# A change to a kernel

A Trainium2 kernel in raw Bass. Each change is traced through the code before it is run; then its result is given, and at the end why.

## The inputs

From the reference program:

~~~python
kernel_name = 'mk_recurrent_d1_jaxref_r8_98e8c6'
~~~

The reference program's inputs, by name, type and shape:

~~~text
L0_attn_hidden_states: float32 [8, 512, 128]
L0_attn_in_proj_w: float32 [512, 128]
L0_attn_conv_w: float32 [256, 32, 4]
L0_attn_conv_b: float32 [256]
L0_attn_ln_g: float32 [256]
L0_attn_ln_b: float32 [256]
L0_attn_fc_w: float32 [128, 256]
L0_attn_fc_b: float32 [128]
L0_attn_cproj_w: float32 [256, 128]
L0_attn_cproj_b: float32 [256]
L0_attn_out_w: float32 [128, 256]
L0_ffn_ln1_w: float32 [128]
L0_ffn_ln1_b: float32 [128]
L0_ffn_w_qkv: float32 [128, 384]
L0_ffn_w_proj: float32 [128, 128]
L0_ffn_ln2_w: float32 [128]
L0_ffn_ln2_b: float32 [128]
L0_ffn_gate_w: float32 [128, 8]
L0_ffn_gate_b: float32 [8]
L0_ffn_w1: float32 [8, 128, 512]
L0_ffn_w2: float32 [8, 512, 128]
~~~

## The kernel

This version passes the check below. Parts that the changes do not touch are left out, as marked.

~~~python
from contextlib import ExitStack
import numpy as np
import concourse.bass as bass
from concourse import mybir
F32 = mybir.dt.float32
FR = mybir.dt.float32r
BF16 = mybir.dt.bfloat16
I32 = mybir.dt.int32
U32 = mybir.dt.uint32
ALU = mybir.AluOpType
ACT = mybir.ActivationFunctionType
AX = mybir.AxisListType
P = 128
EPS = 1e-5
NB, L, D = 8, 512, 128
NT = L // P
CI = 256
NC = CI // P
TAPS = 4
H = 16
DK = D // H
HG = 4
NG = H // HG
PADL = TAPS - 1
NE = 8
HID = 512
NHC = HID // P
SCALE = float(DK) ** -0.5
ROW = 4 * D + 1
SEG = NB * L + 2 * P
TILE = 2 * P
N_TILES = NB * L // TILE + NE
# ... lines 33 to 39 stand in the diff
     ln1_w, ln1_b, w_qkv, w_proj, ln2_w, ln2_b, gate_w, gate_b, w_exp,
     ident_in, ones_pattern, expert_rank, segment_start, token_no, before, tile_no, tile_edges) = ins
    x_v = x.rearrange("b (t p) d -> b p t d", p=P)
# ... lines 43 to 46 left out
    with ExitStack() as ctx:
# ... lines 48 to 51 left out
        ps = ctx.enter_context(nc.psum_tensor("ps", [P, 8, 512], F32))
        prob = sb("prob", [P, 2 * HG, NT, L])
        blk_sb = prob[:, 7, 0:2, :].rearrange("p a n -> p (a n)").rearrange("p (j c n) -> p j c n", j=TAPS, c=NC)
# ... lines 55 to 57 left out
        ident = sb("ident", [P, P])
# ... lines 59 to 68 left out
        wqkv_sb = sb("wqkv_sb", [P, 3 * D])
        wproj_sb = sb("wproj_sb", [P, D])
        ln2w_sb = sb("ln2w_sb", [P, 1])
        ln2b_sb = sb("ln2b_sb", [P, 1])
        gw_sb = sb("gw_sb", [P, NE])
# ... lines 74 to 81 left out
        before_bf = sb("before_bf", [P, P], BF16)
        ones_bf = sb("ones_bf", [P, P], BF16)
        ones = sb("ones", [P, P])
# ... lines 85 to 91 left out
        s_bias = sb("s_bias", [P, 1])
# ... lines 93 to 102 left out
        xn1T = sb("xn1T", [P, L])
        qk_hl = sb("qk_hl", [P, 4, L], FR)
        q_st = sb("q_st", [P, NG, L], FR)
        k_one = sb("k_one", [P, H, L], FR)
        v_sb = sb("v_sb", [P, NT, H, 32])
# ... lines 108 to 116 left out
        h_rs = sb("h_rs", [P, NT])
        diag = sb("diag", [P, NT, P])
        rbc = sb("rbc", [P, L])
        zr = sb("zr", [P, L])
        zb = sb("zb", [P, L])
        tz = sb("tz", [P, L])
        s1 = sb("s1", [P, L])
        sT = sb("sT", [P, L])
        mx = sb("mx", [P, NG, NT, HG])
# ... lines 126 to 133 left out
        xn2 = row[:, :, 0:D]
        x2 = row[:, :, D:2 * D]
        s_tok = row[:, :, 2 * D:3 * D]
# ... lines 137 to 143 left out
        x3T = sb("x3T", [P, L])
        lg = sb("lg", [P, NT, NE])
# ... lines 146 to 149 left out
        hot = sb("hot", [P, NT, NE], BF16)
# ... lines 151 to 154 left out
        slot = sb("slot", [P, NT], U32)
# ... lines 156 to 205 left out
        S = {n: sem(n) for n in names}
# ... lines 207 to 209 left out
        stacked = [sem(f"stacked{half}") for half in range(2)]
        c_placed = [sem(f"c_placed{g}") for g in range(NG)]
        weights = [(ident[:], ident_in), (w_h_sb, w_h), (w_gT_sb[:], w_gT), (blk_sb, conv_blk), (cb_sb[:], conv_b),
                   (lng_sb[:], ln_g), (lnb_sb[:], ln_b), (fcT_sb[:], fcT), (fcb_sb[:], fc_b), (cproj_sb, cproj),
                   (cpb_sb[:], cproj_b), (outT_sb[:], outT), (ln1w_sb[:], ln1_w), (ln1b_sb[:], ln1_b), (wqkv_sb[:], w_qkv),
                   (wproj_sb[:], w_proj), (ln2w_sb[:], ln2_w), (ln2b_sb[:], ln2_b), (gw_sb[:], gate_w), (gb_sb[:], gate_b),
# ... lines 216 to 220 left out
        def expert_tiles(eng, step):
            for r in range(BUFS):
                step(r, r, True, False)
            with eng.Fori(1, PASSES - 1) as n:
                for r in range(BUFS):
                    step(n * BUFS + r, r, False, False)
            for r in range(BUFS):
# ... lines 228 to 233 stand in the diff
            with eng.Fori(2, NB - 1) as b:
                body(b, False, False, False)
            body(NB - 1, False, False, True)
        with nc.Block() as block:
            @block.sync
            def _(sp):
# ... lines 240 to 245 left out
                def spill_qk(b, first):
                    sp.wait_ge(S["qk_split"], 2 * b + 2)
                    sp.dma_start(qk_dram, qk_hl[:].bitcast(F32)).then_inc(S["qk_spilled"], 16)
                def stack_qk(b, first, half):
# ... lines 250 to 252 left out
                    else:
                        part(sp)
                        sp.wait_ge(S["e_done"], H * NT * (b - 1) + H * NT // 2 * (half + 1))
                    groups = slice(half * NG // 2, (half + 1) * NG // 2)
                    for copy, (q_piece, k_piece) in enumerate(((0, 2), (1, 2), (0, 3))):
                        rows = slice(32 * copy, 32 * copy + 32)
                        src = qk_dram[:, q_piece, :].rearrange("(g r) n -> r g n", g=NG)[:, groups, :]
                        sp.dma_start(q_st[rows, groups, :].bitcast(F32), src).then_inc(stacked[half], 16)
                        for j in range(HG):
# ... lines 262 to 264 left out
                            sp.dma_start(dst.bitcast(F32), src).then_inc(stacked[half], 16)
# ... lines 266 to 268 left out
                def body(b, first, second, last):
# ... lines 270 to 272 left out
                    if not first:
                        sp.wait_ge(S["scattered"], 64 * b)
                    sp.dma_start(x_row, x_v[b]).then_inc(S["xrow_loaded"], 16)
                    for g in range(NG):
                        sp.wait_ge(S["crow_ready"], NG * b + g + 1)
                        sp.dma_start(q_st[C_ROW:C_ROW + 2 * HG, g, :].bitcast(F32),
                                     crow[:].bitcast(F32)).then_inc(c_placed[g], 16)
                    if not last:
                        for half in range(2):
                            sp.wait_ge(stacked[half], 240 * b + 240)
# ... lines 283 to 285 left out
                sp.wait_ge(S["scattered"], 64 * NB)
                sp.wait_ge(S["tiles_ready"], 3)
                sp.wait_ge(S["pad_set"], 2)
                for e in range(NE):
                    at = sp.value_load(pad_row[0:1, e:e + 1], min_val=0, max_val=NE * SEG - TILE)
# ... lines 291 to 307 left out
            def _(pe):
                mm = nc.tensor.matmul
                tr = nc.tensor.transpose
                pe.wait_ge(S["wts_loaded"], 16 * len(weights))
                pe.wait_ge(S["setup_dve"], 3)
# ... lines 313 to 322 left out
                for c in range(NC):
                    mm(ps[:, 4, 0:1], outT_sb[:, c, :], cpb_sb[:, c:c + 1], start=(c == 0), stop=(c == NC - 1))
                for c in range(NC):
                    last = mm(ps[:, 5, 0:D], cproj_sb[:, c, :], outT_sb[:, c, :], start=(c == 0), stop=(c == NC - 1))
                last.then_inc(S["setup_pe"], 1)
                def p_transpose(b):
                    pe.wait_ge(S["xn_ready"], b + 1)
                    for t in range(NT):
                        last = tr(ps[:, 0, t * P:(t + 1) * P], xn[:, t, :], ident[:])
                    last.then_inc(S["xT_done"], 1)
                    for t in range(NT):
                        last = tr(ps[:, 1, t * P:(t + 1) * P], xn1[:, t, :], ident[:])
                    last.then_inc(S["xT_done"], 1)
                def p_qk(b):
                    pe.wait_ge(S["xn1T_ready"], b + 1)
# ... lines 338 to 358 stand in the diff
                    pe.wait_ge(S["sq_ready"], 2 * b + 2)
                    for c in range(NC):
                        mm(ps[0:32, 4, :], ones[:, 0:32], hm[:, c, :], start=(c == 0), stop=(c == NC - 1),
                           skip_group_check=True)
                        last = mm(ps[32:64, 4, :], ones[:, 0:32], sq[:, c, :], start=(c == 0), stop=(c == NC - 1),
                                  skip_group_check=True)
                    last.then_inc(S["sums_done"], 1)
                def a_stat_transpose(b):
                    pe.wait_ge(S["srow_ready"], b + 1)
                    part(pe)
                    for t in range(NT):
                        last = tr(ps[:, 5, t * 64:(t + 1) * 64], srow[:, t * P:(t + 1) * P], ident[0:64, 0:64])
                    last.then_inc(S["statT_done"], 1)
                def a_z(b):
                    for c in range(NC):
                        last = mm(ps[:, 6, :], fcc[:, c, :], hm[:, c, :], start=(c == 0), stop=(c == NC - 1))
# ... lines 375 to 381 stand in the diff
                        mm(ps[:, 7, :], outT_sb[:, c, :], hm[:, c, :], start=(c == 0), stop=False)
                    pe.wait_ge(S["s1_ready"], b + 1)
                    mm(ps[:, 7, :], w_so[:], s1[:], start=False, stop=True).then_inc(S["sT_done"], 1)
                def a_s_transpose(b):
                    pe.wait_ge(S["sT_ready"], b + 1)
                    pe.wait_ge(S["zr_ready"], b + 1)
# ... lines 388 to 403 stand in the diff
                    for t in range(NT):
                        last = tr(ps[0:2 * HG, 7, t * P:(t + 1) * P], negc[:, g, t, :].bitcast(F32), ident[:])
                    last.then_inc(S["cT_done"], 1)
                def e_step(b, first, g, k):
                    n = g * HG * NT + k
                    if not (first and n < 2):
                        pe.wait_ge(S["exp_done"], H * NT * b + n - 1)
                    mt = k % NT
                    mm(ps[:, 4 + n % 2, :], k_one[:, g * HG + k // NT, mt * P:(mt + 1) * P], q_st[:, g, :],
                       start=True, stop=True).then_inc(S["e_done"], 1)
                def pv(b, g, mt):
                    if mt == 0:
                        pe.wait_ge(S["exp_done"], H * NT * b + HG * NT * (g + 1))
# ... lines 417 to 424 left out
                def y_transpose(b, g):
# ... lines 426 to 428 left out
                    for t in range(NT):
                        last = tr(ps[:, 7, t * P:(t + 1) * P], yraw[:, t * P:(t + 1) * P], ident[:])
                    last.then_inc(S["yT_done"], 1)
                def f_y(b):
                    pe.wait_ge(S["ynorm_ready"], NG * b + NG)
                    for t in range(NT):
                        last = tr(ps[:, 2, t * P:(t + 1) * P], ytok[:, t].rearrange("p g j d -> p (g j d)"), ident[:])
                    last.then_inc(S["ytT_done"], 1)
                def f_proj(b):
                    pe.wait_ge(S["yTs_ready"], b + 1)
                    for t in range(NT):
                        last = mm(ps[:, 3, t * D:(t + 1) * D], yTs[:, t * P:(t + 1) * P], wproj_sb[:], start=True,
                                  stop=True, skip_group_check=True)
                    last.then_inc(S["proj_done"], 1)
# ... lines 443 to 468 stand in the diff
                pe.wait_ge(S["setup_act"], 2)
                p_transpose(0)
# ... lines 471 to 549 stand in the diff
                                    pe.wait_ge(S["crow_ready"], NG * b + NG)
                                y_transpose(b, g - 2)
                    for mt in range(NT):
# ... lines 553 to 558 left out
                f_xn2(NB - 1)
# ... lines 560 to 603 left out
                pe.wait_ge(S["base_ready"], NB + 1)
# ... lines 605 to 608 left out
            def _(act):
                A = nc.scalar.activation
                act.preload_act_table(ACT.Exp)
                act.wait_ge(S["setup_pe"], 1)
                A(wc[:].rearrange("p j c -> p (j c)"), ps[:, 0:2, :].rearrange("p k n -> p (k n)"), ACT.Copy,
                  scale=0.5).then_inc(S["setup_act"], 1)
                act.wait_ge(S["setup_pe"], 3)
                A(w_so[:], ps[:, 5, 0:D], ACT.Copy, scale=0.5).then_inc(S["setup_act"], 1)
                def p_xT(b, first):
                    act.wait_ge(S["xT_done"], 2 * b + 1)
                    if not first:
                        act.wait_ge(S["conv_done"], 2 * b)
                    A(xnT[:, PADL:PADL + L], ps[:, 0, :], ACT.Copy).then_inc(S["xnT_ready"], 1)
# ... lines 622 to 624 left out
                    A(xn1T[:], ps[:, 1, :], ACT.Identity, bias=ln1b_sb[:], scale=ln1w_sb[:]).then_inc(S["xn1T_ready"], 1)
                def p_v(b, first):
                    act.wait_ge(S["v_done"], b + 1)
                    if first:
                        act.wait_ge(S["ones_set"], 6)
# ... lines 630 to 636 stand in the diff
                p_v(0, True)
                def exp_step(b, first, g, k):
                    n = g * HG * NT + k
                    act.wait_ge(S["e_done"], H * NT * b + n + 1)
# ... lines 641 to 645 left out
                    A(prob[:, (g % 2) * HG + k // NT, k % NT, :], ps[:, 4 + n % 2, :], ACT.Exp,
                      scale=SCALE).then_inc(S["exp_done"], 1)
                def y_copy(b, g, first):
                    act.wait_ge(S["pv_done"], NG * b + g + 1)
# ... lines 650 to 655 stand in the diff
                        act.wait_ge(S["proj_done"], b)
                    A(yTs[:], ps[:, 2, :], ACT.Copy).then_inc(S["yTs_ready"], 1)
                def f_x3T(b, first):
# ... lines 659 to 665 stand in the diff
                        if not first:
                            act.wait_ge(S["u_ready"], 2 * b)
                        A(th[:, c, :], ps[:, 4 + c, :], ACT.Tanh, scale=0.5).then_inc(S["tanh_ready"], 1)
# ... lines 669 to 671 left out
                    for c in range(NC):
# ... lines 673 to 675 left out
                        A(sq[:, c, :], hm[:, c, :], ACT.Square).then_inc(S["sq_ready"], 1)
# ... lines 677 to 679 left out
                    A(srow[:], ps[0:64, 4, :], ACT.Copy).then_inc(S["srow_ready"], 1)
                    if not first:
                        f_x3T(b - 1, second)
# ... lines 683 to 705 stand in the diff
                                p_xT(b + 1, False)
                    y_copy(b, NG - 1, first)
                batches(act, body)
# ... lines 709 to 711 left out
                def x3_scale(i, r, start):
# ... lines 713 to 715 left out
                    A(x3s[r % 2], ps[:, r % 2, 0:TILE], ACT.Identity, bias=ln2b_sb[:], scale=ln2w_sb[:])\
                        .then_inc(S["x3s_ready"], 1)
                def gelu(i, r, start):
                    for half in range(2):
                        act.wait_ge(S["hid_done"], 2 * i + half + 1)
# ... lines 721 to 724 left out
                def y_out(i, r, start):
# ... lines 726 to 728 left out
                    A(yTe, ps[:, 4 + r % 2, 0:TILE], ACT.Copy).then_inc(S["yTe_ready"], 1)
                def tanh_half(i, r, start):
# ... lines 731 to 733 left out
                    A(te, fe, ACT.Tanh, scale=0.5).then_inc(S["te_ready"], 1)
# ... lines 735 to 745 left out
            def _(pool):
                G = nc.gpsimd
                def p_norm(b, first):
# ... lines 749 to 754 left out
                    G.tensor_tensor(x_rs[:], x_ve[:], neg_half[:], ALU.pow).then_inc(S["xp_chain"], 1)
                    pool.wait_ge(S["xp_chain"], chain + 1)
                    G.tensor_tensor(x_tmp[:, 0, :], x_mv[:, :, 1], x_rs[:], ALU.mult).then_inc(S["xp_chain"], 1)
                    pool.wait_ge(S["xp_chain"], chain + 2)
                    G.tensor_tensor(x_tmp[:, 1, :], x_tmp[:, 0, :], x_rs[:], ALU.mult).then_inc(S["xp_chain"], 1)
                    pool.wait_ge(S["xp_chain"], chain + 3)
                    part(pool)
                    G.tensor_scalar(x_tmp[:, 2, :], x_tmp[:, 1, :], EPS, None, ALU.add).then_inc(S["xp_chain"], 1)
                    pool.wait_ge(S["xp_chain"], chain + 4)
                    G.tensor_tensor(x_r1[:], x_tmp[:, 2, :], neg_half[:], ALU.pow).then_inc(S["x_r1"], 1)
                    for t in range(NT):
                        G.tensor_scalar(xn[:, t, :], x_tok[:, t, :], x_mv[:, t, 0:1], x_rs[:, t:t + 1],
                                        ALU.subtract, ALU.mult).then_inc(S["xn_part"], 1)
# ... lines 768 to 773 left out
                def scatter_rows(b):
                    pool.wait_ge(S["slot_ready"], b + 1)
                    pool.wait_ge(S["stok_ready"], b + 1)
# ... lines 777 to 780 left out
                    for t in range(NT):
                        G.indirect_dma_start(rows_dram, bass.IndirectOffsetOnAxis(slot[:, t:t + 1], 0), row[:, t, :],
                                             None, bounds_check=NE * SEG - 1, oob_is_err=False)\
                            .then_inc(S["scattered"], 16)
                pool.wait_ge(S["ones_set"], 8)
                p_norm(0, True)
                def f_norm(b, first):
# ... lines 788 to 791 left out
                    G.tensor_tensor(f_rs[:], f_ve[:], neg_half[:], ALU.pow).then_inc(S["f_rs_ready"], 1)
                    if not first:
                        pool.wait_ge(S["scattered"], 64 * b)
# ... lines 795 to 801 left out
                def number_rows(b):
                    G.tensor_scalar(no_row, no_now[:], 1.0, None, ALU.mult).then_inc(S["norow_ready"], 1)
                    pool.wait_ge(S["norow_ready"], b + 1)
                    part(pool)
                    G.tensor_scalar(no_now[:], no_now[:], float(L), None, ALU.add).then_inc(S["no_next"], 1)
                def body(b, first, second, last):
# ... lines 808 to 813 left out
                    G.tensor_scalar(xres[:].rearrange("p t d -> p (t d)"), xn[:].rearrange("p t d -> p (t d)"), 1.0,
                                    None, ALU.mult).then_inc(S["xres_ready"], 1)
                    if not first:
                        number_rows(b - 1)
                    pool.wait_ge(S["h_var_ready"], b + 1)
# ... lines 819 to 824 stand in the diff
                    if not first:
                        pool.wait_ge(S["s1_ready"], b)
                        part(pool)
                    G.tensor_scalar(zb[:], zr[:], fc_bias[:, 0:1], None, ALU.add).then_inc(S["zb_ready"], 1)
                    if not last:
                        p_norm(b + 1, False)
                G.tensor_scalar(no_now[:], tok_sb[:], 1.0, None, ALU.mult).then_inc(S["no_next"], 1)
# ... lines 832 to 835 left out
                G.memset(pad.rearrange("p h r -> p (h r)"), 0.0).then_inc(S["pad_set"], 1)
                pool.wait_ge(S["pad_set"], 1)
                G.memset(pad[:, :, 4 * D:4 * D + 1], NO_TOKEN).then_inc(S["pad_set"], 1)
                def weigh_store(i, r, start, end):
# ... lines 840 to 842 left out
                    G.tensor_tensor(sg, rt[r][:, :, 2 * D:3 * D], ge, ALU.mult).then_inc(S["sg_ready"], 1)
# ... lines 844 to 854 left out
            def _(dve):
                V = nc.vector
                V.memset(ones[:], 1.0).then_inc(S["ones_set"], 1)
                V.memset(neg_half[:], -0.5).then_inc(S["ones_set"], 1)
                V.memset(mean_w[:], 1.0 / CI).then_inc(S["setup_dve"], 1)
                V.memset(xnT[:, 0:PADL], 0.0).then_inc(S["setup_dve"], 1)
                V.memset(v_sb[:].rearrange("p t h d -> p (t h d)"), 0.0).then_inc(S["ones_set"], 1)
                dve.wait_ge(S["wts_loaded"], 16 * len(weights))
                dve.wait_ge(S["ones_set"], 3)
                V.memset(v_sb[:, :, :, DK:DK + 1], 1.0).then_inc(S["ones_set"], 1)
                V.tensor_tensor(fcg, fcT_sb[:], lng_sb[:].rearrange("p (c o) -> p c o", o=1).to_broadcast([P, NC, D]),
                                ALU.mult).then_inc(S["setup_dve"], 1)
# ... lines 867 to 873 left out
                V.tensor_copy(q_st[:], zero).then_inc(S["ones_set"], 1)
                V.tensor_copy(before_bf[:], before_sb[:])
                V.tensor_copy(ones_bf[:], ones[:]).then_inc(S["ones_set"], 1)
                V.tensor_copy(base[:], seg_sb[:]).then_inc(S["base_ready"], 1)
                V.memset(zeros8[:], 0.0).then_inc(S["ones_set"], 1)
                V.tensor_scalar(half_cb[:], cb_sb[:], 0.5, None, ALU.mult).then_inc(S["setup_dve"], 1)
# ... lines 880 to 893 left out
                def p_split(b, first):
                    for i in range(2):
# ... lines 896 to 900 left out
                        V.tensor_tensor(qk_hl[:, 2 * i + 1, :], ps[:, 2 + i, :], qk_hl[:, 2 * i, :].bitcast(F32),
                                        ALU.subtract).then_inc(S["qk_split"], 1)
                p_stats(0, True)
                dve.wait_ge(S["setup_pe"], 3)
                V.tensor_tensor(fcc[:], fcg, ps[:, 2, 0:D].rearrange("p (o d) -> p o d", o=1).to_broadcast([P, NC, D]),
                                ALU.subtract).then_inc(S["setup_dve"], 1)
                V.tensor_tensor(fc_bias[:], ps[:, 3, 0:1], fcb_sb[:], ALU.add).then_inc(S["setup_dve"], 1)
                V.tensor_copy(s_bias[:], ps[:, 4, 0:1]).then_inc(S["setup_dve"], 1)
                V.tensor_scalar(h_mean[:], ones[:, 0:NT], 0.0, None, ALU.mult).then_inc(S["setup_dve"], 1)
                dve.wait_ge(S["setup_dve"], 8)
                p_split(0, True)
                def reduce_max(b, first, n):
                    head, pair = n // 2, n % 2
                    g, j = head // HG, head % HG
# ... lines 915 to 921 stand in the diff
                    if not first:
                        dve.wait_ge(S["cT_done"], NG * b)
                    V.tensor_scalar(negc[:, g, :, 0:HG], mx[:, g, :, :], -1.0, None, ALU.mult).then_inc(S["negh_ready"], 1)
                    dve.wait_ge(S["negh_ready"], NG * b + g + 1)
                    V.scalar_tensor_tensor(negc[:, g, :, HG:2 * HG], mx[:, g, :, :], -1.0,
                                           negc[:, g, :, 0:HG].bitcast(F32), ALU.mult, ALU.subtract)\
                        .then_inc(S["negc_ready"], 1)
                def c_row(b, first, g):
                    dve.wait_ge(S["cT_done"], NG * b + g + 1)
                    if g > 0:
                        dve.wait_ge(c_placed[g - 1], 16 * b + 16)
                    elif not first:
                        dve.wait_ge(c_placed[NG - 1], 16 * b)
                    V.tensor_copy(crow[:], ps[0:2 * HG, 7, :]).then_inc(S["crow_ready"], 1)
                def y_norm(b, first, g):
# ... lines 937 to 942 left out
                    V.reciprocal(rden[:], yv[:, :, :, DK]).then_inc(S["rden_ready"], 1)
                    dve.wait_ge(S["rden_ready"], NG * b + g + 1)
                    V.tensor_tensor(ytok[:, :, g, :, :], yv[:, :, :, 0:DK],
                                    rden[:].rearrange("p t (j o) -> p t j o", o=1).to_broadcast([P, NT, HG, DK]),
                                    ALU.mult).then_inc(S["ynorm_ready"], 1)
                def f_stats(b, first):
                    dve.wait_ge(S["proj_done"], b + 1)
                    dve.wait_ge(S["xres_ready"], b + 1)
                    if not first:
                        dve.wait_ge(S["scattered"], 64 * b)
# ... lines 953 to 965 left out
                def a_u(b, first, c):
# ... lines 967 to 969 left out
                    V.scalar_tensor_tensor(u[:, c, :], th[:, c, :], 1.0, ps[:, 4 + c, :], ALU.add,
                                           ALU.mult).then_inc(S["u_ready"], 1)
                def a_hm(b, first, c):
                    dve.wait_ge(S["conv_done"], 2 * b + c + 1)
                    dve.wait_ge(S["u_ready"], 2 * b + c + 1)
                    if not first:
                        dve.wait_ge(S["sT_done"], b)
                        dve.wait_ge(S["sq_ready"], 2 * b)
                    V.scalar_tensor_tensor(hm[:, c, :], ps[:, 6 + c, :], half_cb[:, c:c + 1], u[:, c, :], ALU.add,
                                           ALU.mult).then_inc(S["hm_ready"], 1)
                def body(b, first, second, last):
# ... lines 981 to 997 stand in the diff
                    sums = ps[:, 5, 0:4 * 64].rearrange("p (t r) -> p t r", t=NT)
                    V.tensor_scalar(h_mean[:], sums[:, :, 0], 1.0 / CI, None, ALU.mult).then_inc(S["h_chain"], 1)
                    dve.wait_ge(S["h_chain"], chain + 1)
                    V.tensor_tensor(h_msq[:], h_mean[:], h_mean[:], ALU.mult).then_inc(S["h_chain"], 1)
                    dve.wait_ge(S["h_chain"], chain + 2)
                    V.scalar_tensor_tensor(h_var[:], sums[:, :, 32], 1.0 / CI, h_msq[:], ALU.mult,
# ... lines 1004 to 1040 stand in the diff
                    c_row(b, first, 1)
                    if not last:
                        p_stats(b + 1, False)
                    for n in range(18, 24):
# ... lines 1045 to 1053 stand in the diff
                    if not last:
                        p_split(b + 1, False)
                    for g in range(NG - 2):
                        y_norm(b, first, g)
                def step(ins, name, count):
                    ins.then_inc(S[name], 1)
                    dve.wait_ge(S[name], count)
                def wide(a):
                    return a.rearrange("p (t o) -> p t o", o=1).to_broadcast([P, NT, NE])
                def over_tiles(a):
                    return a.rearrange("p (o e) -> p o e", o=1).to_broadcast([P, NT, NE])
# ... lines 1065 to 1071 stand in the diff
                    step(V.tensor_tensor(lg_sc[:], lg_eq[:], over_tiles(erank_sb[:]), ALU.mult), "r_chain", c + 4)
                    step(V.tensor_reduce(lg_first[:], lg_sc[:], AX.X, ALU.max), "r_chain", c + 5)
                    if not first:
                        dve.wait_ge(S["rank_done"], b)
# ... lines 1076 to 1083 stand in the diff
                    V.tensor_tensor(place[:], ranks.rearrange("p (t e) -> p t e", t=NT),
                                    over_tiles(base[:]), ALU.add).then_inc(S["r_chain"], 1)
                    dve.wait_ge(S["r_chain"], c + 6)
                    V.tensor_tensor(base[:], base[:], totals, ALU.add).then_inc(S["base_ready"], 1)
                    dve.wait_ge(S["base_ready"], b + 2)
                    V.tensor_tensor(place_hot[:], place[:], hot[:], ALU.mult).then_inc(S["r_chain"], 1)
                    dve.wait_ge(S["r_chain"], c + 7)
                    V.tensor_reduce(slot_f[:], place_hot[:], AX.X, ALU.add).then_inc(S["slotf_ready"], 1)
                    dve.wait_ge(S["slotf_ready"], b + 1)
                    if not first:
                        dve.wait_ge(S["scattered"], 64 * b)
                    V.tensor_copy(slot[:], slot_f[:]).then_inc(S["slot_ready"], 1)
# ... lines 1096 to 1101 left out
                dve.wait_ge(S["base_ready"], NB + 1)
# ... lines 1103 to 1120 left out
                def combine(i, r, start, end):
# ... lines 1122 to 1134 left out
                    V.scalar_tensor_tensor(ge, te, 1.0, fe, ALU.add, ALU.mult).then_inc(S["ge_ready"], 1)
# ... lines 1136 to 1139 left out
def kernel(L0_attn_hidden_states, L0_attn_in_proj_w, L0_attn_conv_w, L0_attn_conv_b, L0_attn_ln_g, L0_attn_ln_b,
# ... lines 1141 to 1196 left out
    ins = [nc.dram_tensor(f"{n}_dram", a.shape, mybir.dt.from_np(a.dtype), kind="ExternalInput").ap()
# ... lines 1198 to 1202 left out
~~~

## The check

Each version is built for the chip and then run in the instruction-level simulator with its race detector on. The run must end, and the outputs must be finite and agree with the reference within bounds. A version can fail by a data race, a semaphore race, a deadlock, NaN or inf, wrong values, a read of memory that it has not written, or a refusal by the build. The simulator fills memory that was never written with NaN and refuses most reads of bytes that still belong to an earlier tile. The race detector takes semaphore waits and drains, with what follows from them, as order. Queue order serves between TensorE's matmuls and transposes, except in the row-tile case below; on another engine it does not order a compute instruction's write after an earlier compute instruction's read, whatever the distance. It also counts as data races, when nothing orders them, two engines on one PSUM bank and 32-partition quadrant, reads included; two matmuls from different row tiles of one tiling mode into one bank and quadrant; and two Pool instructions in which different Q7 cores both read or both write the same 16 partitions, the cores being counted from each operand's start partition. A wait on an engine's compute instruction covers its earlier compute instructions. Most reads of SBUF or PSUM bytes last written under another tensor's name are refused, padding included.

## Change 1, to the kernel above

~~~diff
--- before.py
+++ after.py
@@ -33,7 +33,8 @@
 BUFS = 4
 PASSES = N_TILES // BUFS
 NO_TOKEN = 2.0 ** 20
-R_COL = 256
+LEAD = 11
+N_PAIRS = H * NT // 2
 C_ROW = 96
 def fused_block(nc, ins, out):
     (x, w_h, w_gT, conv_blk, conv_b, ln_g, ln_b, fcT, fc_b, cproj, cproj_b, outT,
@@ -228,6 +229,8 @@
                 step((PASSES - 1) * BUFS + r, r, False, True)
         def loads_of(i, r):
             return 16 // BUFS * (i - r) + 16
+        def slot_of(n):
+            return 0 if n < LEAD else n % 2
         def batches(eng, body):
             body(0, True, False, False)
             body(1, False, True, False)
@@ -338,21 +341,22 @@
                     mm(ps[:, 2, :], wqkv_sb[:, 0:D], xn1T[:], start=True, stop=True).then_inc(S["qk_done"], 1)
                     mm(ps[:, 3, :], wqkv_sb[:, D:2 * D], xn1T[:], start=True, stop=True).then_inc(S["qk_done"], 1)
                 def p_v(b):
-                    pe.wait_ge(S["xnT_ready"], b + 1)
                     pe.wait_ge(S["xn1T_ready"], b + 1)
-                    for t in range(NT):
-                        last = mm(ps[:, 0, t * D:(t + 1) * D], xn1T[:, t * P:(t + 1) * P], wqkv_sb[:, 2 * D:3 * D],
+                    pe.wait_ge(S["qk_split"], 2 * b + 1)
+                    for t in range(NT):
+                        last = mm(ps[:, 2, t * D:(t + 1) * D], xn1T[:, t * P:(t + 1) * P], wqkv_sb[:, 2 * D:3 * D],
                                   start=True, stop=True, skip_group_check=True)
                     last.then_inc(S["v_done"], 1)
                 def a_gate(b, c):
                     pe.wait_ge(S["xnT_ready"], b + 1)
                     mm(ps[:, 4 + c, :], w_gT_sb[:, c * P:(c + 1) * P], xnT[:, PADL:PADL + L],
                        start=True, stop=True).then_inc(S["gate_done"], 1)
-                def a_conv(b, c):
-                    for j in range(TAPS):
+                def a_conv(b, c, half):
+                    for j in (2 * half, 2 * half + 1):
                         last = mm(ps[:, 6 + c, :], wc[:, j, c * P:(c + 1) * P], xnT[:, j:j + L],
                                   start=(j == 0), stop=(j == TAPS - 1))
-                    last.then_inc(S["conv_done"], 1)
+                    if half:
+                        last.then_inc(S["conv_done"], 1)
                 def a_sums(b):
                     pe.wait_ge(S["hm_ready"], 2 * b + 2)
                     pe.wait_ge(S["u_ready"], 2 * b + 2)
@@ -375,7 +379,7 @@
                     last.then_inc(S["z_done"], 1)
                 def a_rbc(b):
                     pe.wait_ge(S["diag_ready"], b + 1)
-                    mm(ps[:, 5, :], ones[:], diag[:].rearrange("p t n -> p (t n)"), start=True,
+                    mm(ps[:, 7, :], ones[:], diag[:].rearrange("p t n -> p (t n)"), start=True,
                        stop=True).then_inc(S["rbc_done"], 1)
                 def a_out(b):
                     for c in range(NC):
@@ -388,16 +392,16 @@
                     for t in range(NT):
                         last = tr(ps[:, 6, t * P:(t + 1) * P], sT[:, t * P:(t + 1) * P], ident[:])
                     last.then_inc(S["stok_done"], 1)
-                def m_pair(b, first, n):
+                def m_pair(b, n):
                     head, pair = n // 2, n % 2
-                    slot = n % 2
-                    if not (first and n < 2):
-                        pe.wait_ge(S["max_done"], H * 2 * b + n - 1)
+                    if 0 < n < LEAD:
+                        pe.wait_ge(S["max_done"], N_PAIRS * b + n)
+                    if n > LEAD:
+                        pe.wait_ge(S["max_done"], N_PAIRS * b + n - 1)
                     for i in range(2):
                         t = 2 * pair + i
-                        last = mm(ps[:, 2 * slot + i, :], q_st[0:C_ROW, head // HG, t * P:(t + 1) * P],
-                                  k_one[0:C_ROW, head, :],
-                                  start=True, stop=True)
+                        last = mm(ps[:, 2 * slot_of(n) + i, :], q_st[0:C_ROW, head // HG, t * P:(t + 1) * P],
+                                  k_one[0:C_ROW, head, :], start=True, stop=True)
                     last.then_inc(S["m_done"], 1)
                 def c_transpose(b, g):
                     pe.wait_ge(S["negc_ready"], NG * b + g + 1)
@@ -443,26 +447,26 @@
                 def f_xn2(b):
                     pe.wait_ge(S["xn2_ready"], b + 1)
                     for t in range(NT):
-                        last = tr(ps[:, 7, t * P:(t + 1) * P], xn2[:, t, :], ident[:])
+                        last = tr(ps[:, 2, t * P:(t + 1) * P], xn2[:, t, :], ident[:])
                     last.then_inc(S["xn2T_done"], 1)
                 def r_logits(b):
                     pe.wait_ge(S["x3T_ready"], b + 1)
                     for t in range(NT):
-                        last = mm(ps[:, 5, R_COL + t * NE:R_COL + (t + 1) * NE], x3T[:, t * P:(t + 1) * P], gw_sb[:],
+                        last = mm(ps[:, 3, t * NE:(t + 1) * NE], x3T[:, t * P:(t + 1) * P], gw_sb[:],
                                   start=True, stop=True, skip_group_check=True)
                     last.then_inc(S["lg_done"], 1)
                 def r_ranks(b):
                     pe.wait_ge(S["hot_ready"], b + 1)
                     for t in range(NT):
-                        at = R_COL + (NT + t) * NE
+                        at = (NT + t) * NE
                         for earlier in range(t):
-                            mm(ps[:, 5, at:at + NE], ones_bf[:], hot[:, earlier, :], start=(earlier == 0),
+                            mm(ps[:, 3, at:at + NE], ones_bf[:], hot[:, earlier, :], start=(earlier == 0),
                                stop=False, skip_group_check=True)
-                        mm(ps[:, 5, at:at + NE], before_bf[:], hot[:, t, :], start=(t == 0), stop=True,
+                        mm(ps[:, 3, at:at + NE], before_bf[:], hot[:, t, :], start=(t == 0), stop=True,
                            skip_group_check=True)
-                    at = R_COL + 2 * NT * NE
-                    for t in range(NT):
-                        last = mm(ps[:, 5, at:at + NE], ones_bf[:], hot[:, t, :], start=(t == 0), stop=(t == NT - 1),
+                    at = 2 * NT * NE
+                    for t in range(NT):
+                        last = mm(ps[:, 3, at:at + NE], ones_bf[:], hot[:, t, :], start=(t == 0), stop=(t == NT - 1),
                                   skip_group_check=True)
                     last.then_inc(S["rank_done"], 1)
                 pe.wait_ge(S["setup_dve"], 8)
@@ -471,79 +475,84 @@
                 p_qk(0)
                 p_v(0)
                 def body(b, first, second, last):
+                    pe.wait_ge(S["xn1T_ready"], b + 1)
+                    pe.wait_ge(stacked[0], 240 * b + 240)
                     if not first:
                         y_transpose(b - 1, NG - 2)
+                    m_pair(b, 0)
+                    if not first:
                         pe.wait_ge(S["exp_done"], H * NT * b)
                     a_gate(b, 0)
                     if not first:
                         y_transpose(b - 1, NG - 1)
                     a_gate(b, 1)
-                    a_conv(b, 0)
-                    if not first:
-                        pe.wait_ge(S["qk_split"], 2 * b + 2)
+                    m_pair(b, 1)
+                    a_conv(b, 0, 0)
+                    m_pair(b, 2)
+                    a_conv(b, 0, 1)
+                    m_pair(b, 3)
+                    pe.wait_ge(S["v_ready"], b + 1)
+                    pe.wait_ge(S["qk_split"], 2 * b + 2)
+                    if not first:
                         f_y(b - 1)
-                    a_conv(b, 1)
+                    a_conv(b, 1, 0)
+                    m_pair(b, 4)
+                    a_conv(b, 1, 1)
+                    m_pair(b, 5)
                     if not first:
                         f_proj(b - 1)
-                    pe.wait_ge(S["v_ready"], b + 1)
-                    pe.wait_ge(S["xn1T_ready"], b + 1)
-                    pe.wait_ge(stacked[0], 240 * b + 240)
-                    m_pair(b, first, 0)
-                    if first:
-                        pe.wait_ge(S["qk_split"], 2)
-                    else:
+                    m_pair(b, 6)
+                    a_sums(b)
+                    m_pair(b, 7)
+                    a_stat_transpose(b)
+                    a_z(b)
+                    m_pair(b, 8)
+                    if not first:
+                        f_xn2(b - 1)
+                    c_transpose(b, 0)
+                    m_pair(b, 9)
+                    if not first:
                         pe.wait_ge(S["x2_ready"], b)
-                    m_pair(b, first, 1)
-                    a_sums(b)
-                    for n in range(2, 4):
-                        m_pair(b, first, n)
-                    a_stat_transpose(b)
-                    if not first:
-                        f_xn2(b - 1)
-                    a_z(b)
-                    for n in range(4, 6):
-                        m_pair(b, first, n)
-                    if not first:
-                        pe.wait_ge(S["h_var_ready"], b + 1)
                         r_logits(b - 1)
-                    for n in range(6, 9):
-                        m_pair(b, first, n)
+                    m_pair(b, 10)
                     if not first:
                         r_ranks(b - 1)
-                    for n in range(9, 11):
-                        m_pair(b, first, n)
-                    if not first:
-                        pe.wait_ge(S["base_ready"], b + 1)
+                    pe.wait_ge(S["crow_ready"], NG * b + 1)
                     a_rbc(b)
-                    for n in range(11, 13):
-                        m_pair(b, first, n)
-                    if not first:
-                        pe.wait_ge(S["x3T_ready"], b)
-                    c_transpose(b, 0)
-                    for n in range(13, 16):
-                        m_pair(b, first, n)
-                    pe.wait_ge(S["crow_ready"], NG * b + 1)
-                    a_out(b)
-                    a_s_transpose(b)
-                    pe.wait_ge(S["stok_ready"], b + 1)
-                    pe.wait_ge(S["rbc_ready"], b + 1)
+                    pe.wait_ge(S["h_var_ready"], b + 1)
+                    pe.wait_ge(S["srow_ready"], b + 1)
                     pe.wait_ge(stacked[1], 240 * b + 240)
                     for g in range(NG):
                         pe.wait_ge(c_placed[g], 16 * b + 16)
                         for k in range(HG * NT):
                             e_step(b, first, g, k)
-                            if g < 2 and k % 2 == 0:
-                                m_pair(b, first, (g + 2) * 8 + k // 2)
-                            if g > 0 and k % 4 == 1:
+                            n = LEAD + 11 * g + k - (k + 1) // 3
+                            if g < 2 and k % 3 != 2 and n < N_PAIRS:
+                                if n == LEAD and not first:
+                                    pe.wait_ge(S["x3T_ready"], b)
+                                    pe.wait_ge(S["base_ready"], b + 1)
+                                m_pair(b, n)
+                            if g > 0 and k % 4 == 3:
                                 pv(b, g - 1, k // 4)
-                            if k == 3 and g < NG - 1:
-                                c_transpose(b, g + 1)
+                            if (g, k) == (0, 9):
+                                pe.wait_ge(S["rbc_ready"], b + 1)
+                                c_transpose(b, 1)
+                            if (g, k) == (0, 12):
+                                pe.wait_ge(S["crow_ready"], NG * b + 2)
+                                a_out(b)
+                            if (g, k) == (1, 1):
+                                a_s_transpose(b)
+                                pe.wait_ge(S["stok_ready"], b + 1)
+                            if (g, k) == (1, 5):
+                                c_transpose(b, 2)
+                            if (g, k) == (2, 3):
+                                c_transpose(b, 3)
                             if g == 2 and k == 2 and not last:
-                                pe.wait_ge(S["max_done"], H * 2 * (b + 1))
+                                pe.wait_ge(S["max_done"], N_PAIRS * (b + 1))
                                 p_transpose(b + 1)
                             if g == 2 and k == 8 and not last:
                                 p_qk(b + 1)
-                            if g == 2 and k == 12 and not last:
+                            if g == 3 and k == 2 and not last:
                                 p_v(b + 1)
                             if g > 1 and k == 8:
                                 if g == 2:
@@ -630,7 +639,7 @@
                     else:
                         act.wait_ge(S["pv_done"], NG * b)
                     for t in range(NT):
-                        last = A(v_sb[:, t, :, 0:DK], ps[:, 0, t * D:(t + 1) * D].rearrange("p (h d) -> p h d", h=H),
+                        last = A(v_sb[:, t, :, 0:DK], ps[:, 2, t * D:(t + 1) * D].rearrange("p (h d) -> p h d", h=H),
                                  ACT.Copy)
                     last.then_inc(S["v_ready"], 1)
                 p_xT(0, True)
@@ -650,6 +659,22 @@
                     if not (first and g == 0):
                         act.wait_ge(S["yT_done"], NG * b + g)
                     A(yraw[:], ps[:, 6, :], ACT.Copy).then_inc(S["yraw_ready"], 1)
+                def s_tanh(b, first):
+                    act.wait_ge(S["zb_ready"], b + 1)
+                    if not first:
+                        act.wait_ge(S["s1_ready"], b)
+                    A(tz[:], zb[:], ACT.Tanh, scale=0.5).then_inc(S["tz_ready"], 1)
+                def s_bias_add(b, first):
+                    act.wait_ge(S["sT_done"], b + 1)
+                    act.wait_ge(S["setup_dve"], 8)
+                    if not first:
+                        act.wait_ge(S["stok_done"], b)
+                    A(sT[:], ps[:, 7, :], ACT.Identity, bias=s_bias[:]).then_inc(S["sT_ready"], 1)
+                def s_copy(b, first):
+                    act.wait_ge(S["stok_done"], b + 1)
+                    if not first:
+                        act.wait_ge(S["scattered"], 64 * b)
+                    A(s_tok, ps[:, 6, :].rearrange("p (t d) -> p t d", t=NT), ACT.Copy).then_inc(S["stok_ready"], 1)
                 def f_yTs(b, first):
                     act.wait_ge(S["ytT_done"], b + 1)
                     if not first:
@@ -659,7 +684,7 @@
                     act.wait_ge(S["xn2T_done"], b + 1)
                     if not first:
                         act.wait_ge(S["lg_done"], b)
-                    A(x3T[:], ps[:, 7, :], ACT.Identity, bias=ln2b_sb[:], scale=ln2w_sb[:]).then_inc(S["x3T_ready"], 1)
+                    A(x3T[:], ps[:, 2, :], ACT.Identity, bias=ln2b_sb[:], scale=ln2w_sb[:]).then_inc(S["x3T_ready"], 1)
                 def body(b, first, second, last):
                     for c in range(NC):
                         act.wait_ge(S["gate_done"], 2 * b + c + 1)
@@ -683,23 +708,16 @@
                     act.wait_ge(S["rbc_done"], b + 1)
                     if not first:
                         act.wait_ge(S["zr_ready"], b)
-                    A(rbc[:], ps[:, 5, :], ACT.Copy).then_inc(S["rbc_ready"], 1)
-                    act.wait_ge(S["zb_ready"], b + 1)
-                    if not first:
-                        act.wait_ge(S["s1_ready"], b)
-                    A(tz[:], zb[:], ACT.Tanh, scale=0.5).then_inc(S["tz_ready"], 1)
-                    act.wait_ge(S["sT_done"], b + 1)
-                    act.wait_ge(S["setup_dve"], 8)
-                    if not first:
-                        act.wait_ge(S["stok_done"], b)
-                    A(sT[:], ps[:, 7, :], ACT.Identity, bias=s_bias[:]).then_inc(S["sT_ready"], 1)
-                    act.wait_ge(S["stok_done"], b + 1)
-                    if not first:
-                        act.wait_ge(S["scattered"], 64 * b)
-                    A(s_tok, ps[:, 6, :].rearrange("p (t d) -> p t d", t=NT), ACT.Copy).then_inc(S["stok_ready"], 1)
+                    A(rbc[:], ps[:, 7, :], ACT.Copy).then_inc(S["rbc_ready"], 1)
                     for g in range(NG):
                         for k in range(HG * NT):
                             exp_step(b, first, g, k)
+                            if (g, k) == (0, 5):
+                                s_tanh(b, first)
+                            if (g, k) == (0, 14):
+                                s_bias_add(b, first)
+                            if (g, k) == (1, 2):
+                                s_copy(b, first)
                             if g > 0 and k == HG * NT - 1:
                                 y_copy(b, g - 1, first)
                             if g == 2 and k == 4 and not last:
@@ -819,6 +837,12 @@
                     if not first:
                         pool.wait_ge(S["diag_ready"], b)
                     G.tensor_tensor(h_rs[:], h_ve[:], neg_half[:], ALU.pow).then_inc(S["h_rs_ready"], 1)
+                    pool.wait_ge(S["h_rs_ready"], b + 1)
+                    if not first:
+                        pool.wait_ge(S["rbc_done"], b)
+                    G.tensor_tensor(diag[:], ident[:].rearrange("p (o n) -> p o n", o=1).to_broadcast([P, NT, P]),
+                                    h_rs[:].rearrange("p (t o) -> p t o", o=1).to_broadcast([P, NT, P]),
+                                    ALU.mult).then_inc(S["diag_ready"], 1)
                     if not first:
                         scatter_rows(b - 1)
                     pool.wait_ge(S["zr_ready"], b + 1)
@@ -915,7 +939,7 @@
                     dve.wait_ge(S["m_done"], H * 2 * b + n + 1)
                     if n % 8 == 0 and not first:
                         dve.wait_ge(S["negc_ready"], NG * b)
-                    V.tensor_reduce(mx[:, g, 2 * pair:2 * pair + 2, j], ps[:, 2 * (n % 2):2 * (n % 2) + 2, :], AX.X,
+                    V.tensor_reduce(mx[:, g, 2 * pair:2 * pair + 2, j], ps[:, 2 * slot_of(n):2 * slot_of(n) + 2, :], AX.X,
                                     ALU.max).then_inc(S["max_done"], 1)
                 def split_max(b, first, g):
                     dve.wait_ge(S["max_done"], H * 2 * b + 8 * (g + 1))
@@ -981,17 +1005,21 @@
                     chain = 3 * b + 1
                     if not first:
                         y_norm(b - 1, second, NG - 2)
+                    reduce_max(b, first, 0)
                     a_u(b, first, 0)
                     if not first:
                         y_norm(b - 1, second, NG - 1)
                     a_u(b, first, 1)
+                    reduce_max(b, first, 1)
+                    reduce_max(b, first, 2)
                     a_hm(b, first, 0)
+                    reduce_max(b, first, 3)
+                    reduce_max(b, first, 4)
                     a_hm(b, first, 1)
-                    reduce_max(b, first, 0)
+                    reduce_max(b, first, 5)
                     if not first:
                         f_stats(b - 1, second)
-                    for n in range(1, 4):
-                        reduce_max(b, first, n)
+                    reduce_max(b, first, 6)
                     dve.wait_ge(S["statT_done"], b + 1)
                     if not first:
                         dve.wait_ge(S["h_rs_ready"], b)
@@ -1004,37 +1032,29 @@
                                            ALU.subtract).then_inc(S["h_chain"], 1)
                     dve.wait_ge(S["h_chain"], chain + 3)
                     V.tensor_scalar(h_ve[:], h_var[:], 0.0, EPS, ALU.max, ALU.add).then_inc(S["h_var_ready"], 1)
-                    for n in range(4, 7):
-                        reduce_max(b, first, n)
+                    reduce_max(b, first, 7)
+                    split_max(b, first, 0)
+                    reduce_max(b, first, 8)
+                    c_row(b, first, 0)
+                    reduce_max(b, first, 9)
                     if not first:
                         r_first(b - 1, second)
-                    for n in range(7, 9):
-                        reduce_max(b, first, n)
-                    split_max(b, first, 0)
-                    dve.wait_ge(S["h_rs_ready"], b + 1)
-                    if not first:
-                        dve.wait_ge(S["rbc_done"], b)
-                    V.tensor_tensor(diag[:], ident[:].rearrange("p (o n) -> p o n", o=1).to_broadcast([P, NT, P]),
-                                    h_rs[:].rearrange("p (t o) -> p t o", o=1).to_broadcast([P, NT, P]),
-                                    ALU.mult).then_inc(S["diag_ready"], 1)
+                    reduce_max(b, first, 10)
                     if not first:
                         r_place(b - 1, second)
-                    for n in range(9, 12):
-                        reduce_max(b, first, n)
+                    reduce_max(b, first, 11)
                     dve.wait_ge(S["z_done"], b + 1)
                     dve.wait_ge(S["rbc_ready"], b + 1)
                     if not first:
                         dve.wait_ge(S["zb_ready"], b)
                     V.tensor_tensor(zr[:], ps[:, 6, :], rbc[:], ALU.mult).then_inc(S["zr_ready"], 1)
-                    reduce_max(b, first, 12)
-                    c_row(b, first, 0)
-                    reduce_max(b, first, 13)
+                    for n in range(12, 15):
+                        reduce_max(b, first, n)
                     dve.wait_ge(S["tz_ready"], b + 1)
                     if not first:
                         dve.wait_ge(S["sT_done"], b)
                     V.scalar_tensor_tensor(s1[:], tz[:], 1.0, zb[:], ALU.add, ALU.mult).then_inc(S["s1_ready"], 1)
-                    for n in range(14, 16):
-                        reduce_max(b, first, n)
+                    reduce_max(b, first, 15)
                     split_max(b, first, 1)
                     reduce_max(b, first, 16)
                     reduce_max(b, first, 17)
@@ -1045,9 +1065,8 @@
                         reduce_max(b, first, n)
                     split_max(b, first, 2)
                     reduce_max(b, first, 24)
-                    reduce_max(b, first, 25)
                     c_row(b, first, 2)
-                    for n in range(26, 32):
+                    for n in range(25, 32):
                         reduce_max(b, first, n)
                     split_max(b, first, 3)
                     c_row(b, first, 3)
@@ -1065,7 +1084,7 @@
                 def r_first(b, first):
                     c = 7 * b
                     dve.wait_ge(S["lg_done"], b + 1)
-                    step(V.tensor_tensor(lg[:], ps[:, 5, R_COL:R_COL + NT * NE].rearrange("p (t e) -> p t e", t=NT),
+                    step(V.tensor_tensor(lg[:], ps[:, 3, 0:NT * NE].rearrange("p (t e) -> p t e", t=NT),
                                          over_tiles(gb_sb[:]), ALU.add), "r_chain", c + 1)
                     step(V.tensor_reduce(lg_top[:], lg[:], AX.X, ALU.max), "r_chain", c + 2)
                     step(V.tensor_tensor(lg_eq[:], lg[:], wide(lg_top[:]), ALU.is_equal), "r_chain", c + 3)
@@ -1076,8 +1095,8 @@
                     V.tensor_tensor(hot[:], lg_sc[:], wide(lg_first[:]), ALU.is_equal).then_inc(S["hot_ready"], 1)
                 def r_place(b, first):
                     c = 7 * b
-                    ranks = ps[:, 5, R_COL + NT * NE:R_COL + 2 * NT * NE]
-                    totals = ps[:, 5, R_COL + 2 * NT * NE:R_COL + (2 * NT + 1) * NE]
+                    ranks = ps[:, 3, NT * NE:2 * NT * NE]
+                    totals = ps[:, 3, 2 * NT * NE:(2 * NT + 1) * NE]
                     dve.wait_ge(S["hot_ready"], b + 1)
                     dve.wait_ge(S["rank_done"], b + 1)
                     dve.wait_ge(S["base_ready"], b + 1)
~~~

### Trace

1. The hunks in order.
- Constants: `R_COL` goes; `LEAD = 11` and `N_PAIRS = 32` come.
- `slot_of`: slot 0 (banks 0,1) for n < 11, then n % 2.
- PE helpers: `p_v` moves from bank 0 to bank 2. `a_conv` is split into halves. `a_rbc` moves from bank 5 to bank 7. `m_pair` gets new waits. `f_xn2` moves from bank 7 to bank 2. Logits and ranks move from bank 5 to bank 3.
- PE `body`: all pieces are re-interleaved. `a_out`, `a_s_transpose` and their waits move into the e loop.
- ACT: `v_sb` reads bank 2, x3T reads bank 2, and rbc reads bank 7. `s_tanh`, `s_bias_add` and `s_copy` are called inside the exp loop.
- Pool: takes over `diag`.
- DVE: reordered reductions, bank 3 for routing, no `diag`.

2. Does the pair numbering cover 0..31 once? PE issues n = 0..10 before the loop. In the loop `n = LEAD + 11 * g + k - (k + 1) // 3` with `k % 3 != 2`. For g=0: k=0→11, 1→12, 3→13, 4→14, 6→15, 7→16, 9→17, 10→18, 12→19, 13→20, 15→21. For g=1: k=0→22 up to k=13→31, and k=15→32 is rejected by `n < N_PAIRS`. Every pair appears once, in order.

3. Are banks 0-3 reused safely by the pairs? For 0 < n < 11 the wait `max_done >= 32b + n` means reductions 0..n-1 are done, so banks 0,1 are free. Pair 11 has no max wait and takes banks 2,3. At b = 0 these were last read by the split and the v copy, and PE has waited on `qk_split` and `v_ready`. Later batches add `x3T_ready, b` and `base_ready, b + 1`, which cover the bank 2 and bank 3 reads. Pair 12 waits for 32b+11, so reduction 10 on slot 0 is done. Pair 13 waits for 32b+12, which covers reduction 11 on slot 1.

4. Can the prelude block at b = 0? PE: pairs 0, 1, 2, 3 around the gates and conv(0), then conv(1) around pairs 4 and 5. DVE: reduce 0, `a_u` 0, `a_u` 1, reduce 1, 2, `a_hm` 0, reduce 3, 4, `a_hm` 1, reduce 5. Pair 3 needs reduction 2, which precedes `a_hm` 0. Conv(1,1) follows pair 4, which needs reduction 3, and `a_hm` 1 follows reduction 4. Each needed item is earlier on the other queue. Pair 8 needs reduction 7, after the h_var chain, whose `statT_done` PE has already issued. `c_transpose(b, 0)` needs `split_max` 0, after reduction 7. All advance.

5. Is Pool's `diag` fed and protected? Pool waits `h_rs_ready, b + 1` for its own result and `rbc_done, b` before overwriting. `ident` is loaded before DVE passes `wts_loaded`, and Pool waited for `ones_set` 8, whose later increments follow that wait. Both inputs and the output are SBUF, so GpSimd's lack of PSUM access, which the Trainium skill states, is not at issue.

6. Bank 7 takes, in turn, `c_transpose` 0, rbc, `c_transpose` 1, `a_out`, `c_transpose` 2. PE waits `crow_ready, NG * b + 1` before rbc, `rbc_ready` before transpose 1, and `crow_ready, NG * b + 2` before `a_out`. Inside `a_s_transpose`, `sT_ready` covers ACT's read of `a_out` before transpose 2 at (1,5). Banks 4 and 5 are free at the first e step through `srow_ready` and `h_var_ready`.

7. Follow the s path through the e loop at b = 0. ACT runs `s_tanh` after exp (0,5). It needs zb, which follows zr; DVE reaches zr after reduction 11, whose pair is issued at (0,0). PE's `a_out` at (0,12) needs `s1_ready`, after reduction 14 (pair at (0,4)) and tz, and `crow_ready` 2, after reduction 17 (pair at (0,9)). These advance. ACT runs `s_bias_add` after exp (0,14), when `a_out` at (0,12) is already issued, so `sT_ready` reaches 1.

8. Does the last link, `s_copy`, close the same way? PE at k=1 of g=1 runs `e_step(b, first, 1, 1)`, then `a_s_transpose(b)`, then `pe.wait_ge(S["stok_ready"], b + 1)`. At b = 0 that demands 1. The printed increment of `stok_ready` is the one in `s_copy`, on ACT.

ACT calls `s_copy` under `if (g, k) == (1, 2)`, placed after `exp_step(b, first, g, k)` in the same iteration. That exp step has n = 1·16 + 2 = 18 and begins `act.wait_ge(S["e_done"], H * NT * b + n + 1)`, so it demands 19.

`e_done` is incremented once per `e_step`. By the time PE reaches the wait it has issued n = 0..17, giving 18. The nineteenth is `e_step` (1,2), behind the `stok_ready` wait on PE's own queue.

9. Can anything break that cycle? PE waits for `stok_ready` 1. ACT cannot issue `s_copy` because its in-order stream stands at exp 18 waiting for `e_done` 19. PE cannot give 19 because `e_step` (1,2) follows its wait. The count of 64 `e_done` per batch is what `stack_qk` uses (`H * NT * (b - 1)`), so no second incrementer fits. The omitted waits at the head of `exp_step` could only delay it further. The cycle closes on every schedule.

10. Remaining places, briefly. `c_transpose` 3 at (2,3) follows `c_placed[2]`. `pv` of group g-1 at k = 3, 7, 11, 15 ends before exp of group g+1 writes that half of `prob`. `p_qk(b+1)` at (2,8) follows `max_done, 32(b+1)`, and `p_v(b+1)` waits for `qk_split, 2b+3`, which is after the bank 2 read. None of these is reached, since the stop is in batch 0. The omitted hidden waits decide nothing here.

11. Weighing: the printed lines up to (1,1) show no unordered access. The crossed waits at (1,1) on PE and (1,2) on ACT are certain in the first batch. The forecast is that PE and ACT wait on each other for ever, with DVE, Pool and SP stalling behind them.

Verdict before the run: it deadlocks (chance of passing: 3 in 100).

### Result

The version deadlocked.

~~~text
DeadlockException: Deadlock detected!
simulate(): machine quiescent with 19 timeline(s) still parked — deadlock:
  core 0 I-1054: parked on SemWait { wait: SyncWait { sync_type: semaphore, id: 145, ant_name: Some("stok_ready"), wait_mode: sem_ge_imm, wait_value: Some(1), wait_reg: None }, receive_overhead_ns: 12 }
  core 0 I-124: parked on SemWait { wait: SyncWait { sync_type: semaphore, id: 154, ant_name: Some("crow_ready"), wait_mode: sem_ge_imm, wait_value: Some(3), wait_reg: None }, receive_overhead_ns: 0 }
  core 0 I-3313: parked on SemWait { wait: SyncWait { sync_type: semaphore, id: 155, ant_name: Some("e_done"), wait_mode: sem_ge_imm, wait_value: Some(19), wait_reg: None }, receive_overhead_ns: 8 }
[cut]
~~~

## Trying a fix

Step 8 found this fault. I-1054 is PE waiting for `stok_ready` 1 after `a_s_transpose`; I-3313 is ACT in exp step 18, waiting for `e_done` 19, with `s_copy` behind it. I-124 wants `crow_ready` 3, SP's placing of the third c row, a follower. The rest is cut.

~~~diff
--- before.py
+++ after.py
@@ -717,5 +717,5 @@
                             if (g, k) == (0, 14):
                                 s_bias_add(b, first)
-                            if (g, k) == (1, 2):
+                            if (g, k) == (1, 1):
                                 s_copy(b, first)
                             if g > 0 and k == HG * NT - 1:
~~~

`s_copy` now follows exp step 17, which wants only `e_done` 18, already issued when PE waits. Its `stok_done` comes from `a_s_transpose`, whose `sT_ready` ACT gives after exp (0,14); pair 23 before it needs only reductions 0 to 21. `s_tanh` and `s_bias_add` have no such crossing. The main risk is a hidden fault in batch 1, where the `v_ready` wait now precedes `f_y` while the place of `p_v` on ACT is left out. Chance of passing: 82 in 100.

The patched version passed the check.

The run confirms that the one moved line closes the hang and that no left-out line upsets it; the patched version was not run on a chip. The patch cures the fault. It gives up only exp step 18 running ahead of `s_copy`, and PE's wait stays at (1, 1). The risk the forecast named for batch 1, where the `p_v` call on ACT is left out, did not show. No other place needs mending.

## Why change 1 failed

The rule that decides the case is code arithmetic on in-order queues: the instruction that satisfies a wait must not itself need anything that stands behind that wait. The kernel before the change had both the copy and PE's `stok_ready` wait ahead of the e loop, so no exp stood between them.

A chip would hang too: the Trainium skill's hang guide names unsatisfiable semaphore waits as a usual cause.

The trace in hindsight. The forecast before the first run was right. Steps 8 and 9 decided it and hold: one counts the increments on each side, the other closes the cycle from both queues. Recounted, the pair numbers (0 to 31, with k = 15 of group 1 giving 32), the `max_done` thresholds and the batch total of 64 hold. Step 9 set aside the left-out waits at the head of `exp_step` correctly, since they could only add delay. The bank and reuse checks of steps 3 to 6 and 10 named no second fault; the hang in batch 0 tests little of them, and the patched version's pass is consistent with them.

To carry over. When a wait and the work that satisfies it are both moved into interleaved loops on two engines, count the producer's increments issued before the wait against the count the other engine must see before it reaches that work.
